# A change to a kernel

A Trainium2 kernel in raw Bass. Each change is traced through the code before it is run; then its result is given, and at the end why.

## The inputs

From the reference program:

~~~python
kernel_name = 'mk_seq_postln_d2_jaxref_r8_01b096'
~~~

The reference program's inputs, by name, type and shape:

~~~text
L0_attn_hidden: float32 [2, 1024, 128]
L0_attn_Wk: float32 [128, 128]
L0_attn_Wv: float32 [128, 128]
L0_attn_Wr: float32 [128, 128]
L0_attn_Wo: float32 [128, 128]
L0_attn_time_decay: float32 [128]
L0_attn_time_first: float32 [128]
L0_attn_time_mix_key: float32 [128]
L0_attn_time_mix_value: float32 [128]
L0_attn_time_mix_receptance: float32 [128]
L0_ffn_kernel: bfloat16 [128, 128]
L0_ffn_input_scale: float32 [1]
L0_ffn_kernel_scale: float32 [1]
L0_ffn_bias: bfloat16 [128]
L1_attn_W_in: float32 [512, 128]
L1_attn_conv_w: float32 [256, 4]
L1_attn_conv_b: float32 [256]
L1_attn_k_ssm: float32 [256, 512]
L1_attn_D_skip: float32 [256]
L1_attn_W_out: float32 [128, 256]
L1_ffn_w_r1: float32 [128, 32]
L1_ffn_b_r1: float32 [32]
L1_ffn_w_r2: float32 [32, 8]
L1_ffn_b_r2: float32 [8]
L1_ffn_w_h1: float32 [128, 32]
L1_ffn_b_h1: float32 [32]
L1_ffn_w_h2: float32 [32, 1]
L1_ffn_b_h2: float32 [1]
L1_ffn_expert_w1: float32 [8, 256, 64]
L1_ffn_expert_b1: float32 [8, 64]
L1_ffn_expert_w2: float32 [8, 64, 384]
L1_ffn_expert_b2: float32 [8, 384]
L1_ffn_w_s1: float32 [256, 64]
L1_ffn_b_s1: float32 [64]
L1_ffn_w_s2: float32 [64, 384]
L1_ffn_b_s2: float32 [384]
L1_ffn_shared_weight: float32 []
L1_ffn_w_f1: float32 [128, 256]
L1_ffn_b_f1: float32 [256]
L1_ffn_w_f2: float32 [256, 128]
L1_ffn_b_f2: float32 [128]
L1_ffn_integration_weight: float32 [128]
L1_ffn_mu: float32 [128]
~~~

## The kernel

This version passes the check below. Parts that the changes do not touch are left out, as marked.

~~~python
from contextlib import ExitStack
import numpy as np
import concourse.bass as bass
from concourse import mybir
ALU = mybir.AluOpType
ACT = mybir.ActivationFunctionType
F32 = mybir.dt.float32
BF16 = mybir.dt.bfloat16
U32 = mybir.dt.uint32
P = 128
BATCH = 2
SEQ = 1024
WIN = 256
CHUNKS = SEQ // WIN
TOK = BATCH * WIN
TILES = TOK // P
HALVES = WIN // P
INNER = 256
CC = INNER // P
TAPS = 4
KLEN = 512
EXPERTS = 8
HID = 64
PAIRS = EXPERTS * HID // P
CTRL = 3 * P
ROUNDS = 2
RING = 4
LIVE = 3
HU = PAIRS + 1
BETA, GATE, ALPHA = 1, 2, 0
SEATS = (0, 7, 1, 2, 3, 4, 5, 6)
TILES_HM = 2 * PAIRS - 1
# ... lines 33 to 39 stand in the diff
DT = 0.1
RATIO_TOP = 60.0
LN2 = float(np.log(2.0))
V_TD, V_TF, V_MIX, V_BF1, V_BE1, V_BS1, V_BR1, V_BH1 = 0, 1, 2, 5, 7, 11, 12, 13
V_MU, V_IW, V_BS2, V_BF2 = 14, 15, 16, 19
V_PM3 = 20
V_ALL = 23
W_K, W_V, W_R, W_O = 0, P, 2 * P, 3 * P
W_A = 4 * P
W_IN, W_OUT = 0, 2 * INNER
W_B = W_OUT + CC * P
W_R1, W_H1 = 0, RHID
W_RH = 2 * RHID
W_F1 = 0
W_F2 = W_F1 + 2 * P
W_E1 = W_F2 + 2 * P
W_S1 = W_E1 + 2 * EXPERTS * HID
W_E2 = W_S1 + 2 * P
W_C = W_E2 + PAIRS * CTRL
R_CONV = 0
R_ALL = INNER
B_SIN, B_SK, B_SW, B_BH2 = range(4)
# ... lines 62 to 67 left out
C_PM = C_RANK + EXPERTS
# ... lines 69 to 71 left out
def constants():
    c = np.zeros((P, C_ALL), np.float32)
    c[:, C_ID:C_ID + P] = np.eye(P)
    t = np.arange(WIN)
    freqs = np.concatenate([np.arange(0, WIN, 2), np.arange(1, WIN, 2)])
    angle = np.pi * np.outer(2 * freqs + 1, t).astype(np.float64) / (2 * WIN)
    fwd = np.concatenate([np.cos(angle), -np.sin(angle)]).T
    inv = np.concatenate([np.cos(angle), -np.sin(angle)]) / WIN
    c[:, C_FWD:C_INV] = fwd.reshape(HALVES, P, 2 * WIN).transpose(1, 0, 2).reshape(P, -1)
    c[:, C_INV:C_EG] = inv.reshape(4, P, WIN).transpose(1, 0, 2).reshape(P, -1)
    for g in range(PAIRS):
        c[:, C_EG + g] = EXPERTS - np.repeat(SEATS[2 * g:2 * g + 2], HID)
    c[:, C_E24] = EXPERTS - np.arange(P) % EXPERTS
    c[:, C_RANK:C_PM] = EXPERTS - np.arange(EXPERTS)
    for part in range(3):
        c[part * EXPERTS:(part + 1) * EXPERTS, C_PM + part] = 1.0
    s = np.zeros((EXPERTS, S_ALL), np.float32)
# ... lines 89 to 121 left out
        ins = dve.tensor_scalar(dst[:, j, :], y[:, j, :], mv[:, j, 0:1], rstd[:, j:j + 1], ALU.subtract, ALU.mult)
# ... lines 123 to 128 left out
def two_layers(nc, x_tok, x_feat, vecs, bias8, rows, bcast, biasE, w_a, w_b, k_time, d_skip, w_c, w64, w32, const, consts, out):
    ds = bass.ds
    with ExitStack() as keep:
        def sb(name, shape, dt=F32, stack=keep):
            return stack.enter_context(nc.sbuf_tensor(name, shape, dt))
        def ps(name, shape, dt=F32, stack=keep):
            return stack.enter_context(nc.psum_tensor(name, shape, dt))
        def sem(name):
            return keep.enter_context(nc.semaphore(name))
# ... lines 138 to 140 left out
                pe.matmul(dst.rearrange("p (h c) -> p h c", h=HALVES), ones3, rowsplit[:, R_CONV:R_CONV + INNER].unsqueeze(1).to_broadcast([3, HALVES, INNER]),
                          start=True, stop=False)
            at = dst[:, h * INNER:(h + 1) * INNER]
            for tap in range(TAPS):
                ins = pe.matmul(at, h2w[:, n, h * P + tap:h * P + tap + P], wconv[:, tap, :], start=False, stop=(h == HALVES - 1 and tap == TAPS - 1))
            return ins
        def project_gate(pe, dst, n):
            return pe.matmul(dst.rearrange("p (b t) -> p b t", b=BATCH), wb[:, W_IN + INNER + (n - BATCH) * P:][:, 0:P],
                             h2w[:, :, TAPS - 1:TAPS - 1 + WIN], start=True, stop=True)
        def keep_piece(act, src, c, n):
            if n < BATCH:
                return act.activation(xtm[:, ds(c, 1), n * HALVES:(n + 1) * HALVES, :].rearrange("p a h c -> p (a h) c"),
                                      src.rearrange("p (h c) -> p h c", h=HALVES), ACT.Silu)
            return act.activation(zs[:, ds(c, 1), n - BATCH, :].rearrange("p a t -> p (a t)"), src, ACT.Silu)
        vec = sb("vec", [P, V_ALL])
        cst = sb("cst", [P, C_ALL])
        cstb = sb("cstb", [EXPERTS, S_ALL], BF16)
        bcs = sb("bcs", [P, B_ALL])
        ident = cst[:, C_ID:C_ID + P]
        ones3 = cstb[0:3, S_ONE:S_ALL]
        neghalf = sb("neghalf", [P, TILES])
        rowsplit = sb("rowsplit", [3, R_ALL], BF16)
# ... lines 163 to 169 stand in the diff
        xtm = sb("xtm", [P, CHUNKS, TILES, INNER])
        zs = sb("zs", [P, CHUNKS, CC, TOK])
        spec = sb("spec", [P, 2, 2, 2, INNER])
        SPN = BATCH * INNER
        abc = sb("abc", [P, 3, 2, 2, SPN])
        tt = sb("tt", [P, 2, SPN])
        ys = sb("ys", [P, CC, TOK])
        normB = [sb(f"{n}B", [P, TILES, w] if w > 1 else [P, TILES]) for n, w in (("stats", 6), ("mv", 2), ("ve", 1), ("rstd", 1))]
        fwd_done = sem("fwd_done")
        prod_done = sem("prod_done")
        Z_ready = sem("Z_ready")
        inv_done = sem("inv_done")
        gate_done = sem("gate_done")
        out_done = sem("out_done")
        res_read = sem("res_read")
        b_var = sem("b_var")
        b_rstd = sem("b_rstd")
        x3_ready = sem("x3_ready")
        b_steps = sem("b_steps")
        bsteps = Steps(None, b_steps)
        def forward_half(pe, c, e, banks, ahead=0):
# ... lines 191 to 287 left out
        with ExitStack() as st:
# ... lines 289 to 302 left out
            bef = sb("bef", [3 * EXPERTS, CTRL], F32, st)
            parts = sb("parts", [3 * EXPERTS, 3, max(R_ALL, CTRL)], BF16, st)
            kt = wc[:, BATCH * (1 + SEQ):BATCH * (1 + SEQ) + KLEN // P * INNER].rearrange("p (k c) -> p k c", c=INNER)
            dskip = sb("dskip", [1, INNER], F32, st)
            q32 = sb("q32", [P, TOK], F32, st)
            qm = sb("qm", [P, TOK], F32, st)
# ... lines 309 to 312 left out
            ksb = sb("ksb", [P, TOK], F32, st)
            vsb = sb("vsb", [P, TOK], F32, st)
            thr = sb("thr", [P, TOK], F32, st)
            expo = sb("expo", [P, 3, TOK], F32, st)
            e2v = sb("e2v", [P, TOK], F32, st)
            dif = sb("dif", [P, TOK], F32, st)
            dn = e2v
            rwkv = sb("rwkv", [P, TOK], F32, st)
# ... lines 321 to 325 left out
            xbf = sb("xbf", [P, TOK], BF16, st)
            xq = sb("xq", [P, TOK], BF16, st)
# ... lines 328 to 330 left out
            def round_fp8(steps, src, dst, tmp, r):
# ... lines 332 to 336 left out
                over = float(np.float32(3.4028234e38) / np.float32(464.0))
# ... lines 338 to 400 left out
            def _(sp):
                sp.dma_start(vec[:, :], vecs).then_inc(vec_in, 16)
# ... lines 403 to 408 left out
                sp.dma_start(wrh[:, :], w_c[:, 0:W_RH]).then_inc(c_in, 16)
                sp.dma_start(ws2[:, :], w64).then_inc(c_in, 16)
                sp.dma_start(w32s[:, :], w32).then_inc(c_in, 16)
# ... lines 412 to 416 left out
            def _(act):
                act.dma_start(hT[:, :, 1:1 + WIN], x_feat[:, :, 0:WIN]).then_inc(first_in, 16)
                act.dma_start(cstb[:, :], consts).then_inc(consts_in, 16)
                act.dma_start(rowf[:, :], rows.partition_broadcast(3)).then_inc(row_in, 16)
                for part in range(3):
                    act.dma_start(bef[part * EXPERTS:(part + 1) * EXPERTS, :], biasE).then_inc(consts_in, 16)
# ... lines 423 to 425 left out
                act.dma_start(cst[:, :], const).then_inc(consts_in, 16)
                act.wait_ge(vec_in, 2 * 16)
                act.activation(der[:, DTD:DTD + 1], vec[:, V_TD:V_TD + 1], ACT.Exp).then_inc(decay_exp, 1)
# ... lines 429 to 433 left out
                def scaled(y, dst, scratch, ready):
                    stats, mv, ve, rstd, shift = scratch
                    for j in range(TILES):
                        ins = act.activation(dst[:, j, :], y[:, j, :], ACT.Identity, scale=rstd[:, j:j + 1], bias=shift[:, j:j + 1])
# ... lines 438 to 443 left out
                def one(c):
                    if valid(c):
# ... lines 446 to 449 left out
                        act.activation(der[:, DEXP:DEXP + 1], vec[:, V_TD:V_TD + 1], ACT.Exp)
# ... lines 451 to 453 left out
                    if valid(c):
# ... lines 455 to 458 left out
                        act.activation(expo[:, 2, :], dif[:, :], ACT.Relu, scale=-1.0, bias=der[:, DTOP:DTOP + 1]).then_inc(relu_ready, 1)
                        act.wait_ge(relu_ready, c + 1)
                        act.activation(expo[:, 2, :], expo[:, 2, :], ACT.Exp, scale=-1.0, bias=der[:, DTOP:DTOP + 1]).then_inc(exp_out, 1)
# ... lines 462 to 626 left out
            def _(dve):
                s = Steps(dve, setup)
                dve.wait_ge(vec_in, 2 * 16)
                s.link(dve.tensor_scalar(der[:, DOM:DOM + 3], vec[:, V_MIX:V_MIX + 3], -1.0, 1.0, ALU.mult, ALU.add))
                for q in range(3):
                    for k, scale in enumerate((vec[:, V_MIX + q:V_MIX + q + 1], der[:, DOM + q:DOM + q + 1])):
# ... lines 633 to 657 left out
                def maxima(c):
# ... lines 659 to 665 left out
                    dve.scalar_tensor_tensor(pair(dif[:, :]), pair(ksb[:, :]), vec[:, V_TF:V_TF + 1], prev(mx, c), ALU.add, ALU.subtract).then_inc(dif_ready, 1)
# ... lines 667 to 707 left out
                def one(c):
# ... lines 709 to 726 left out
                    if c == CHUNKS:
                        products(dve, 0, 0, (psk, psv))
                        rounded(c - 1)
                        split(bef[:, :], be2split[0:3 * EXPERTS, :], cst[:, C_PM:C_PM + 3], late_split)
# ... lines 731 to 741 left out
                split(rowf[:, :], rowsplit[:, :], vec[:, V_PM3:V_PM3 + 3], bias_split)
# ... lines 743 to 747 left out
        with ExitStack() as s2:
            buf = lambda name, shape, dt=F32: s2.enter_context(nc.sbuf_tensor(name, shape, dt))
            twice = lambda name, shape, dt=F32: [buf(f"{name}{p}", shape, dt) for p in range(2)]
            scal = buf("scal", [P, 6])
            half = buf("half", [P, CTRL // P])
            iwh = buf("iwh", [P, 2])
            identb = buf("identb", [P, P], BF16)
            spare = buf("spare", [1, NJ])
            cpair = buf("cpair", [P, 2, LIVE, TOK])
            ohT = buf("ohT", [P, 2, TOK], BF16)
            idxm = buf("idxm", [P, 2, TOK], BF16)
            g1 = buf("g1", [RHID + 1, TOK])
            lg = buf("lg", [P, TILES, EXPERTS])
            top = buf("top", [P, TILES, 8])
            won = buf("won", [P, 2, TILES, EXPERTS])
            ranks = buf("ranks", [P, 2, TILES])
            lower = buf("lower", [P, TILES])
            topb = twice("topb", [P, TILES, 2], BF16)
            gap = twice("gap", [P, TILES])
            tg = twice("tg", [P, TILES])
            h = buf("h", [P, PAIRS, TOK])
            hsh = buf("hsh", [P, TOK])
            hm = buf("hm", [P, RING_HM, TOK])
            sps = twice("sps", [P, SLOTS, TOK])
            gts = twice("gts", [P, SLOTS, TOK])
            al = buf("al", [P, SLOTS, TOK])
            base = buf("base", [P, TOK])
# ... lines 775 to 781 stand in the diff
            x3T = lambda c: xtm[:, c, 0:2, :].rearrange("p a t -> p (a t)")
            idx = lambda c: xtm[:, c, 2:4, :].rearrange("p a t -> p (a t)").bitcast(BF16).rearrange("p (k t) -> p k t", k=2)
            xs = lambda c: zs[:, c, 0, :]
            vs = lambda c: zs[:, c, 1, :]
            Xb = [s2.enter_context(nc.psum_tensor(f"specbank{i}", [P, 512], F32)) for i in range(2)]
            Yb = [s2.enter_context(nc.psum_tensor(f"timebank{i}", [P, 512], F32)) for i in range(2)]
            ring = [s2.enter_context(nc.psum_tensor(f"ring{i}", [P, 512], F32)) for i in range(RING)]
            S = {n: sem("m_" + n) for n in (
                "scal_set sw_tanh ident_cast picked gap_ready tg_ready full kept hm_ready xn_ready "
                "refined y_turned c_var c_rstd out_ready out_sent oh_ready biases_doubled one_set steps").split()}
            block = s2.enter_context(nc.Block())
            def order(turn, route_hidden, logits, spread, hidden, pair, shared, tail, forward, inverse, project_out, turn_back):
                def hiddens(j, lo=0, hi=HU):
                    for e in range(lo, hi):
                        hidden(j, e)
                def beta(j):
                    pair(j, BETA)
# ... lines 799 to 805 stand in the diff
                route_hidden(0)
                hiddens(0)
                logits(0)
                forward(1, 1)
                spread(0)
                beta(0)
# ... lines 812 to 823 stand in the diff
                hidden(1, HU - 1)
                route_hidden(1)
                beta(1)
                logits(1)
                pair(1, ALPHA)
                shared(1, ALPHA)
                forward(2, 1)
                spread(1)
                hiddens(2)
                pair(1, GATE)
# ... lines 834 to 845 stand in the diff
                route_hidden(2)
                hiddens(3)
                logits(2)
                pair(2, GATE)
                spread(2)
                tail_around(2, lambda: forward(3, 1))
                beta(3)
                hiddens(4)
                pair(3, GATE)
                beta(4)
                tail_around(3, lambda: shared(4, ALPHA))
                pair(4, ALPHA)
                inverse(3, 0)
                inverse(3, 1)
                project_out(3)
# ... lines 861 to 873 stand in the diff
                hiddens(6)
                pair(5, GATE)
                beta(6)
                tail_around(5, lambda: shared(6, ALPHA))
                pair(6, ALPHA)
                hiddens(7)
                pair(6, GATE)
                beta(7)
                tail_around(6, lambda: shared(7, ALPHA))
                pair(7, ALPHA)
                turn_back(6)
# ... lines 885 to 894 stand in the diff
            def numbers():
                table = {}
                def count(*key):
                    table[key] = len(table) + 1
                def spread(c):
                    for k in range(4):
                        count("spread", c, k)
                def pair(j, part, half=None):
                    count("ctl", j, 1, part, half)
                    count("ctl", j, 2, part, half)
                def shared(j, *some):
                    for part in some:
                        count("ctl", j, 0, part, None)
                skip = lambda *key: None
                order(lambda c: count("turn", c), lambda c: count("route", c), lambda c: count("logits", c), spread, lambda j, e: count("hid", j, e),
                      pair, shared, lambda j, what, half=None: count("tail", j, what, half), skip, skip, skip, skip)
                return table
            N = numbers()
            def last_of(j, slot):
                return N["ctl", j, slot, ALPHA if slot == 0 and JOBS[j][1] else GATE, None]
            def part_of(half):
                return slice(0, TOK) if half is None else slice(half * WIN, (half + 1) * WIN)
# ... lines 917 to 926 left out
            def _(sp):
                sp.dma_start(be2split[HID:HID + 3 * EXPERTS, :], be2split[0:3 * EXPERTS, :]).then_inc(S["biases_doubled"], 16)
# ... lines 929 to 937 left out
            def _(pool):
# ... lines 939 to 946 left out
                pool.memset(g1[RHID:RHID + 1, :], 1.0).then_inc(S["one_set"], 1)
# ... lines 948 to 953 left out
            @block.tensor
            def _(pe):
                turned_back = [0]
                inverses = [1]
                def bank(n):
                    after(pe, S["kept"], n - RING)
                    return ring[n % RING]
                def turn(c):
                    dst = bank(N["turn", c])
                    pe.wait_ge(x3_ready, c + 1)
                    for q in range(TILES):
                        ins = pe.transpose(dst[:, q * P:(q + 1) * P], xall[:, c * TILES + q, :], ident)
                    ins.then_inc(S["full"], 1)
                def route_hidden(c):
                    dst = bank(N["route", c])
                    pe.wait_ge(S["kept"], N["turn", c])
                    pe.matmul(dst[0:RHID, :], wrh[:, W_R1:W_R1 + RHID], x3T(c), start=True, stop=True).then_inc(S["full"], 1)
                def logits(c):
                    dst = bank(N["logits", c])
                    pe.wait_ge(S["kept"], N["route", c])
                    if c == 0:
# ... lines 975 to 981 stand in the diff
                        pe.wait_ge(S["ident_cast"], 1)
                    pe.wait_ge(S["picked"], c + 1)
                    for k in range(3):
                        dst = bank(N["spread", c, k])
                        for q in range(TILES):
                            if k < 2:
                                ins = pe.matmul(dst[:, q * P:(q + 1) * P], topb[c % 2][:, q, k:k + 1].to_broadcast([P, P]), identb[:, :], start=True, stop=True)
                                continue
                            for lo, seated in ((0, 0), (HID, 1)):
                                ins = pe.matmul(dst[lo:lo + HID, q * P:(q + 1) * P], topb[c % 2][:, q, seated:seated + 1].to_broadcast([P, HID]), identb[:, :],
                                                start=True, stop=True)
                        ins.then_inc(S["full"], 1)
                    dst = bank(N["spread", c, 3])
                    pe.wait_ge(S["tg_ready"], c + 1)
                    for q in range(TILES):
                        ins = pe.matmul(dst[:, q * P:(q + 1) * P], tg[c % 2][:, q:q + 1].to_broadcast([P, P]), ident, start=True, stop=True)
                    ins.then_inc(S["full"], 1)
                def hidden(j, e):
                    c, rnd = JOBS[j]
                    if e == 0 and rnd == 1:
                        pe.wait_ge(S["refined"], state_job(c) + 1)
                    at = W_S1 if e == 0 else W_E1 + (e - 1) * P
                    more = P if e == 0 else EXPERTS * HID
                    dst = bank(N["hid", j, e])
# ... lines 1006 to 1008 left out
                    ins.then_inc(S["full"], 1)
                def pair(j, part, half=None):
                    c, rnd = JOBS[j]
                    at = part_of(half)
                    first, second = bank(N["ctl", j, 1, part, half]), bank(N["ctl", j, 2, part, half])
                    cols = slice(part * P, (part + 1) * P)
                    if j == 0:
                        pe.wait_ge(S["biases_doubled"], 16)
                    pe.wait_ge(S["oh_ready"], c + 1)
                    pe.matmul(first[:, at], be2split[0:3 * EXPERTS, cols], ohT[0:3 * EXPERTS, c % 2, at], start=True, stop=False)
                    pe.matmul(second[:, at], be2split[HID:HID + 3 * EXPERTS, cols], ohT[HID:HID + 3 * EXPERTS, c % 2, at], start=True, stop=False)
                    pe.wait_ge(S["hm_ready"], TILES_HM * j + 1)
                    for dst, lo in ((first, 0), (second, HID)):
                        pe.matmul(dst[:, at], wc[lo:lo + HID, W_E2 + part * P:W_E2 + (part + 1) * P], hm[lo:lo + HID, seat(j, MIXED), at], start=False, stop=False)
                    for dst, made in ((first, 0), (second, PAIRS)):
                        for g in range(1, PAIRS):
                            pe.wait_ge(S["hm_ready"], TILES_HM * j + g + (1 if made == 0 else PAIRS))
                            w = W_E2 + g * CTRL + part * P
                            ins = pe.matmul(dst[:, at], wc[:, w:w + P], hm[:, seat(j, made + g - 1), at], start=False, stop=(g == PAIRS - 1))
                        ins.then_inc(S["full"], 1)
                def shared(j, *some):
                    pe.wait_ge(S["kept"], N["hid", j, 0])
                    for part in some:
                        dst = bank(N["ctl", j, 0, part, None])
                        lo = HID if part == GATE else 0
                        pe.matmul(dst[:, :], ws2[lo:lo + HID, part * P:(part + 1) * P], hsh[lo:lo + HID, :], start=True, stop=True).then_inc(S["full"], 1)
                def tail(j, what, half=None):
                    at = part_of(half)
                    dst = bank(N["tail", j, what, half])
                    if what == "f1a":
                        pe.wait_ge(S["xn_ready"], j + 1 + (half or 0))
                        ins = pe.matmul(dst[:, at], wc[:, W_F1:W_F1 + P], xn[:, at], start=True, stop=True)
# ... lines 1041 to 1054 stand in the diff
                def inverse(c, cc):
                    if cc == 0:
                        pe.wait_ge(res_read, c)
                        inverses[0] += 1
                    else:
                        pe.wait_ge(gate_done, CC * c)
                        after(pe, S["out_ready"], turned_back[0])
                    inverse_half(pe, c, cc, Yb[cc])
                def project_out(c):
                    project_block(pe, c, Yb[0])
                def turn_back(j, half=None):
                    pe.wait_ge(S["refined"], j + 1 + (half or 0))
                    if half is None:
                        dst, tiles = Yb[1], range(TILES)
                        pe.wait_ge(gate_done, CC * inverses[0])
                        after(pe, S["out_ready"], turned_back[0])
                        turned_back[0] += 1
                    else:
                        dst, tiles = Xb[half], range(half * HALVES, (half + 1) * HALVES)
                        pe.wait_ge(prod_done, 2 * CHUNKS)
                    for q in tiles:
                        ins = pe.transpose(dst[:, q * P:(q + 1) * P], base[:, q * P:(q + 1) * P], ident)
                    ins.then_inc(S["y_turned"], 1)
                pe.wait_ge(c_in, 4 * 16)
                order(turn, route_hidden, logits, spread, hidden, pair, shared, tail, forward, inverse, project_out, turn_back)
            @block.scalar
            def _(act):
                def bank(n):
                    act.wait_ge(S["full"], n)
                    return ring[n % RING]
                def turn(c):
                    src = bank(N["turn", c])
                    act.activation(x3T(c), src[:, :], ACT.Copy).then_inc(S["kept"], 1)
                def route_hidden(c):
                    src = bank(N["route", c])
                    act.activation(g1[0:RHID, :], src[0:RHID, :], ACT.Gelu, bias=vec[0:RHID, V_BR1:V_BR1 + 1]).then_inc(S["kept"], 1)
                def logits(c):
                    src = bank(N["logits", c])
                    after(act, S["picked"], c)
                    act.activation(lg[:, :, :].rearrange("p j e -> p (j e)"), src[:, 0:TILES * EXPERTS], ACT.Copy).then_inc(S["kept"], 1)
                def spread(c):
                    act.wait_ge(S["gap_ready"], c + 1)
                    act.activation(tg[c % 2][:, :], gap[c % 2][:, :], ACT.Tanh, scale=0.5).then_inc(S["tg_ready"], 1)
                    for k in range(2):
                        src = bank(N["spread", c, k])
                        act.activation(idx(c)[:, k, :], src[:, :], ACT.Copy).then_inc(S["kept"], 1)
                    if c >= 2:
                        act.wait_ge(S["hm_ready"], TILES_HM * JOBS.index((c - 2, 1)) + 1)
                    src = bank(N["spread", c, 2])
                    act.activation(idxm[:, c % 2, :], src[:, :], ACT.Copy).then_inc(S["kept"], 1)
                    act.wait_ge(S["scal_set"], 1)
                    if c >= LIVE:
                        act.wait_ge(S["xn_ready"], JOBS.index((c - LIVE, 1)) + 1)
                    src = bank(N["spread", c, 3])
                    act.activation(cpair[:, 0, c % LIVE, :], src[:, :], ACT.Identity, scale=scal[:, HSW:HSW + 1], bias=scal[:, HSW:HSW + 1])
                    act.activation(cpair[:, 1, c % LIVE, :], src[:, :], ACT.Identity, scale=scal[:, NSW:NSW + 1], bias=scal[:, HSW:HSW + 1]).then_inc(S["kept"], 1)
                def hidden(j, e):
                    src = bank(N["hid", j, e])
                    if e == 0:
                        if j > 0:
                            act.wait_ge(S["full"], last_of(j - 1, 0))
                        act.activation(hsh[:, :], src[:, :], ACT.Gelu, bias=vec[:, V_BS1:V_BS1 + 1]).then_inc(S["kept"], 1)
                    else:
                        if e == 1:
                            after(act, S["hm_ready"], TILES_HM * j)
                        act.activation(h[:, e - 1, :], src[:, :], ACT.Gelu, bias=vec[:, V_BE1 + e - 1:V_BE1 + e]).then_inc(S["kept"], 1)
                def experts(j, slot, part, half=None):
                    p = j % 2
                    at = part_of(half)
                    if (slot, part) == (1, BETA):
                        after(act, S["xn_ready"], j - 1)
                    if (slot, part) == (1, ALPHA) and j == 1:
                        after(act, S["xn_ready"], earlier(j, 1))
                    src = bank(N["ctl", j, slot, part, half])
                    if part == BETA:
                        act.activation(sps[p][:, slot, :], src[:, :], ACT.Softplus).then_inc(S["kept"], 1)
                    else:
                        dst = gts[p] if part == GATE else al
                        act.activation(dst[:, slot, at], src[:, at], ACT.Tanh, scale=0.5).then_inc(S["kept"], 1)
                def pair(j, part, half=None):
                    experts(j, 1, part, half)
                    experts(j, 2, part, half)
                def shared(j, *some):
                    p = j % 2
                    for part in some:
                        if part == ALPHA:
                            after(act, S["xn_ready"], earlier(j, 1))
                        src = bank(N["ctl", j, 0, part, None])
                        if part == BETA:
                            act.activation(sps[p][:, 0, :], src[:, :], ACT.Softplus, bias=vec[:, V_BS2 + 1:V_BS2 + 2]).then_inc(S["kept"], 1)
                            act.activation(spare[:, j:j + 1], scal[0:1, 0:1], ACT.Gelu)
                        else:
                            dst = gts[p] if part == GATE else al
                            act.activation(dst[:, 0, :], src[:, :], ACT.Tanh, scale=0.5, bias=half[:, part:part + 1]).then_inc(S["kept"], 1)
                def tail(j, what, half=None):
                    at = part_of(half)
                    src = bank(N["tail", j, what, half])
                    if what in ("f1a", "f1b"):
# ... lines 1153 to 1159 stand in the diff
                    else:
                        act.activation(hl[:, at], src[:, at], ACT.Tanh, scale=0.5, bias=scal[:, BH2:BH2 + 1]).then_inc(S["kept"], 1)
                skip = lambda *key: None
                act.activation(scal[:, TSW:TSW + 1], bcs[:, B_SW:B_SW + 1], ACT.Tanh, scale=0.5).then_inc(S["sw_tanh"], 1)
                act.wait_ge(S["scal_set"], 1)
                order(turn, route_hidden, logits, spread, hidden, pair, shared, tail, skip, skip, skip, skip)
            @block.vector
            def _(dve):
                s = Steps(dve, S["steps"])
                def pick(c):
                    dve.wait_ge(S["kept"], N["logits", c])
                    for q in range(TILES):
                        s.go(dve.max(top[:, q, :], lg[:, q, :]))
                    s.wait()
                    s.go(dve.tensor_tensor(gap[c % 2][:, :], top[:, :, 0], top[:, :, 1], ALU.subtract))
                    rank = cst[:, C_RANK:C_RANK + EXPERTS].unsqueeze(1).to_broadcast([P, TILES, EXPERTS])
                    every = lambda a: a.unsqueeze(2).to_broadcast([P, TILES, EXPERTS])
                    s.go(dve.tensor_tensor(won[:, 0, :, :], lg[:, :, :], every(top[:, :, 0]), ALU.is_equal))
                    s.link(dve.tensor_tensor(won[:, 1, :, :], lg[:, :, :], every(top[:, :, 1]), ALU.is_equal))
                    s.link(dve.tensor_tensor(won[:, :, :, :], won[:, :, :, :], rank.unsqueeze(1).to_broadcast([P, 2, TILES, EXPERTS]), ALU.mult))
                    s.link(dve.tensor_reduce(ranks[:, 0, :], won[:, 0, :, :], mybir.AxisListType.X, ALU.max))
                    s.link(dve.tensor_tensor(won[:, 0, :, :], won[:, 1, :, :], every(ranks[:, 0, :]), ALU.not_equal))
# ... lines 1182 to 1188 left out
                def choices(c):
                    dve.wait_ge(S["kept"], N["spread", c, 2])
                    if c >= 2:
                        dve.wait_ge(S["full"], last_of(JOBS.index((c - 2, 1)), 2))
                    dve.tensor_scalar(ohT[:, c % 2, :], idxm[:, c % 2, :], cst[:, C_E24:C_E24 + 1], None, ALU.is_equal).then_inc(S["oh_ready"], 1)
                def mask(j, g, picked, k):
                    n = TILES_HM * j + k - RING_HM
                    if n >= 0:
                        dve.wait_ge(S["full"], last_of(n // TILES_HM, 1 if n % TILES_HM < MIXED else 2))
                    dve.wait_ge(S["kept"], N["hid", j, g + 1])
# ... lines 1199 to 1218 left out
                def post_beta(j):
                    c, rnd = JOBS[j]
                    sp, gp = sps[j % 2], gts[j % 2]
                    s.link(dve.tensor_scalar(dmx[:, :], state(j), -1.0, vec[:, V_MU:V_MU + 1], ALU.mult, ALU.add))
                    if rnd == 0:
                        dve.wait_ge(S["kept"], N["ctl", j, 2, BETA, None])
                        s.link(dve.tensor_tensor(sp[:, 1:3, :], sp[:, 1:3, :], alike(dmx[:, :]).to_broadcast([P, 2, TOK]), ALU.mult))
                        s.go(dve.tensor_tensor(sp[:, 1:3, :], sp[:, 1:3, :], weights(j), ALU.mult))
                        dve.wait_ge(S["kept"], N["ctl", j, 0, GATE, None])
# ... lines 1228 to 1232 left out
                    else:
                        dve.wait_ge(S["kept"], N["ctl", j, 0, BETA, None])
                        s.link(dve.tensor_tensor(sp[:, :, :], sp[:, :, :], alike(dmx[:, :]).to_broadcast([P, SLOTS, TOK]), ALU.mult))
                def post_alpha(j):
                    sp, gp = sps[j % 2], gts[j % 2]
                    v = alike(vs(JOBS[j][0])).to_broadcast([P, SLOTS, TOK])
                    dve.wait_ge(S["kept"], max(N["ctl", j, slot, ALPHA, None] for slot in range(SLOTS)))
# ... lines 1240 to 1244 left out
                def post_alpha_slots(j):
                    sp, gp = sps[j % 2], gts[j % 2]
                    for slot in range(SLOTS):
                        dve.wait_ge(S["kept"], N["ctl", j, slot, ALPHA, None])
                        s.link(dve.scalar_tensor_tensor(al[:, slot, :], al[:, slot, :], 1.0, vs(JOBS[j][0]), ALU.add, ALU.mult))
                        s.link(dve.scalar_tensor_tensor(sp[:, slot, :], al[:, slot, :], 0.5, sp[:, slot, :], ALU.mult, ALU.add))
                        if slot:
                            s.go(dve.tensor_tensor(sp[:, slot, :], sp[:, slot, :], weights(j)[:, slot - 1, :], ALU.mult))
                        else:
                            s.link(dve.scalar_tensor_tensor(gp[:, 0, :], gp[:, 0, :], 1.0, sp[:, 0, :], ALU.add, ALU.mult))
                            s.go(dve.scalar_tensor_tensor(gp[:, 0, :], gp[:, 0, :], scal[:, SWDT:SWDT + 1], state(j), ALU.mult, ALU.add))
                def post_gate(j, half=None):
                    sp, gp = sps[j % 2], gts[j % 2]
                    at = part_of(half)
                    s.wait()
                    dve.wait_ge(S["kept"], N["ctl", j, 1, GATE, half])
                    s.link(dve.scalar_tensor_tensor(gp[:, 1, at], gp[:, 1, at], 1.0, sp[:, 1, at], ALU.add, ALU.mult))
                    s.go(dve.scalar_tensor_tensor(gp[:, 1, at], gp[:, 1, at], 0.5 * DT, gp[:, 0, at], ALU.mult, ALU.add))
                def post_last(j, half=None):
                    sp, gp = sps[j % 2], gts[j % 2]
                    at = part_of(half)
# ... lines 1266 to 1277 stand in the diff
                    else:
                        dve.tensor_tensor(base[:, at], f2e[:, at], base[:, at], ALU.add).then_inc(S["refined"], 1)
                def turned(j, half):
                    src = Yb[1] if half is None else Xb[half]
                    some = slice(0, TILES) if half is None else slice(half * HALVES, (half + 1) * HALVES)
                    stats, mv, ve, rstd = normC
                    scratch = stats[:, some, :], mv[:, some, :], ve[:, some], rstd[:, some]
                    c, k = JOBS[j][0], rounds_done(j) + (half or 0)
                    y = src[:, :].rearrange("p (q d) -> p q d", q=TILES)[:, some, :]
                    return k, y, xall[:, c * TILES:(c + 1) * TILES, :][:, some, :], scratch
                def finish_stats(j, half=None):
                    k, y, dst, scratch = turned(j, half)
                    dve.wait_ge(S["y_turned"], k + 1)
                    variance(dve, s, y, scratch, S["c_var"])
                def finish_norm(j, half=None):
                    k, y, dst, scratch = turned(j, half)
                    dve.wait_ge(S["c_rstd"], k + 1)
                    normalise(dve, s, y, dst, scratch, S["out_ready"])
                def finish(j):
                    finish_stats(j)
                    finish_norm(j)
                dve.tensor_copy(identb[:, :], ident).then_inc(S["ident_cast"], 1)
                s.go(dve.tensor_scalar(half[:, :], vec[:, V_BS2:V_BS2 + 3], 0.5, None, ALU.mult))
                s.link(dve.tensor_scalar(iwh[:, 0:1], vec[:, V_IW:V_IW + 1], 0.5, None, ALU.mult))
                s.go(dve.tensor_tensor(iwh[:, 1:2], vec[:, V_BF2:V_BF2 + 1], iwh[:, 0:1], ALU.mult))
# ... lines 1303 to 1386 left out
                refine(6)
                post_alpha_slots(7)
                dve.wait_ge(S["y_turned"], rounds_done(6) + 1)
                start_base(7)
                for b in range(BATCH):
                    post_gate(7, b)
                    post_last(7, b)
                finish_stats(6)
                refine(7, 0)
                finish_norm(6)
                refine(7, 1)
                finish_stats(7, 0)
                finish_norm(7, 0)
                finish_stats(7, 1)
                finish_norm(7, 1)
_ARGS = ("x_tok", "x_feat", "vecs", "bias8", "rows", "bcast", "biasE", "w_a", "w_b", "k_time", "d_skip", "w_c", "w64", "w32", "const", "consts")
def layouts(i):
    f = {k.replace("L0_attn_", "a_").replace("L0_ffn_", "q_").replace("L1_attn_", "m_").replace("L1_ffn_", "e_"): np.asarray(v) for k, v in i.items()}
    x = f["a_hidden"]
    def col(v):
        c = np.zeros((P, 1), np.float32)
        c[:v.size, 0] = v
# ... lines 1409 to 1415 stand in the diff
                            f["e_b_h2"].ravel(), f["m_conv_w"].T.ravel()])
    w_b = np.concatenate([f["m_W_in"].T, f["m_W_out"].T.reshape(CC, P, P).transpose(1, 0, 2).reshape(P, -1)], 1)
    e1 = f["e_expert_w1"][list(SEATS)].transpose(1, 0, 2).reshape(2, P, EXPERTS * HID)
    s1 = f["e_w_s1"].reshape(2, P, HID)
    w_c = np.concatenate([f["e_w_r1"], f["e_w_h1"], f["e_w_f1"], f["e_w_f2"].reshape(2, P, P).transpose(1, 0, 2).reshape(P, -1),
                          e1[0], e1[1], s1[0], s1[0], s1[1], s1[1], f["e_expert_w2"][list(SEATS)].reshape(PAIRS, P, CTRL).transpose(1, 0, 2).reshape(P, -1)], 1)
    const, consts = constants()
    return {
        "x_tok": x, "x_feat": x.transpose(2, 0, 1), "vecs": vecs, "bias8": np.concatenate([f["q_kernel"], f["q_bias"].reshape(1, P)]),
# ... lines 1425 to 1431 stand in the diff
    from concourse.bass_utils import run_bass_kernel_spmd
    nc = bacc.Bacc("TRN2", target_bir_lowering=False, num_devices=1)
    arrays, args = {}, []
    placed = layouts(inputs)
    for name in _ARGS:
        a = np.ascontiguousarray(placed[name])
        arrays[f"in_{name}"] = a
        args.append(nc.dram_tensor(f"in_{name}", a.shape, mybir.dt.from_np(a.dtype), kind="ExternalInput").ap())
    args.append(nc.dram_tensor("out", (BATCH, SEQ, P), F32, kind="ExternalOutput").ap())
    two_layers(nc, *args)
    r = run_bass_kernel_spmd(nc, [arrays], core_ids=[0])
    return r.results[0]["out"]
~~~

## The check

Each version is built for the chip and then run in the instruction-level simulator with its race detector on. The run must end, and the outputs must be finite and agree with the reference within bounds. A version can fail by a data race, a semaphore race, a deadlock, NaN or inf, wrong values, a read of memory that it has not written, or a refusal by the build. The simulator fills memory that was never written with NaN and refuses most reads of bytes that still belong to an earlier tile.

## Change 1, to the kernel above

~~~diff
--- before.py
+++ after.py
@@ -33,7 +33,8 @@
 RING_HM = 12
 JOBS = ((0, 0), (0, 1), (1, 0), (2, 0), (1, 1), (3, 0), (2, 1), (3, 1))
 NJ = len(JOBS)
-TAIL = ("f1a", "f1b", "h1", "f2", "halt")
+TAIL = ("h1", "f1a", "f1b", "halt", "f2")
+HIGH = P - 32
 SLOTS = 3
 RHID = 32
 EPS = 1e-5
@@ -163,7 +164,7 @@
         be2split = sb("be2split", [P, CTRL], BF16)
         wrh = sb("wrh", [P, W_RH])
         ws2 = sb("ws2", [P, CTRL])
-        w32s = sb("w32s", [RHID + 1, EXPERTS + P])
+        w32s = sb("w32s", [P, EXPERTS + P])
         wout = sb("wout", [P, CC * P])
         wc = sb("wc", [P, W_C])
         xall = sb("xall", [P, CHUNKS * TILES, P])
@@ -775,7 +776,7 @@
             dmx = buf("dmx", [P, TOK])
             xn = buf("xn", [P, TOK])
             hf = buf("hf", [P, 2, TOK])
-            hh = buf("hh", [RHID, TOK])
+            hh = buf("hh", [P, TOK])
             f2e = buf("f2e", [P, TOK])
             hl = buf("hl", [P, TOK])
             normC = [buf(f"{n}C", [P, TILES, w] if w > 1 else [P, TILES]) for n, w in (("stats", 6), ("mv", 2), ("ve", 1), ("rstd", 1))]
@@ -799,7 +800,7 @@
                     shared(j, BETA, GATE)
                 def tail_around(j, fill):
                     for what in TAIL:
-                        if what == "f2":
+                        if what == "halt":
                             fill()
                         tail(j, what)
                 turn(0)
@@ -812,12 +813,12 @@
                 pair(0, GATE)
                 inverse(1, 0)
                 inverse(1, 1)
+                tail(0, "h1")
                 tail(0, "f1a")
                 tail(0, "f1b")
-                tail(0, "h1")
+                tail(0, "halt")
+                project_out(1)
                 tail(0, "f2")
-                project_out(1)
-                tail(0, "halt")
                 forward(2, 0)
                 hiddens(1, 0, HU - 1)
                 turn(1)
@@ -834,12 +835,12 @@
                 inverse(2, 0)
                 inverse(2, 1)
                 beta(2)
+                tail(1, "h1")
                 tail(1, "f1a")
                 tail(1, "f1b")
                 project_out(2)
-                tail(1, "h1")
+                tail(1, "halt")
                 tail(1, "f2")
-                tail(1, "halt")
                 forward(3, 0)
                 turn(2)
                 turn_back(1)
@@ -861,13 +862,13 @@
                 pair(4, GATE)
                 turn(3)
                 route_hidden(3)
+                tail(4, "h1")
+                logits(3)
                 tail(4, "f1a")
-                logits(3)
                 tail(4, "f1b")
-                tail(4, "h1")
+                tail(4, "halt")
                 tail(4, "f2")
                 hiddens(5)
-                tail(4, "halt")
                 spread(3)
                 turn_back(4)
                 beta(5)
@@ -885,10 +886,10 @@
                 pair(7, GATE, 0)
                 pair(7, GATE, 1)
                 for b in range(BATCH):
-                    for what in ("f1a", "f1b", "h1"):
+                    for what in TAIL[:3]:
                         tail(7, what, b)
                 for b in range(BATCH):
-                    for what in ("f2", "halt"):
+                    for what in TAIL[3:]:
                         tail(7, what, b)
                 for b in range(BATCH):
                     turn_back(7, b)
@@ -975,7 +976,7 @@
                         pe.wait_ge(S["one_set"], 1)
                     for q in range(TILES):
                         at = dst[:, q * EXPERTS:(q + 1) * EXPERTS]
-                        ins = pe.matmul(at, g1[:, q * P:(q + 1) * P], w32s[:, 0:EXPERTS], start=True, stop=True)
+                        ins = pe.matmul(at, g1[:, q * P:(q + 1) * P], w32s[0:RHID + 1, 0:EXPERTS], start=True, stop=True)
                     ins.then_inc(S["full"], 1)
                 def spread(c):
                     if c == 0:
@@ -1041,14 +1042,14 @@
                     elif what == "f1b":
                         ins = pe.matmul(dst[:, at], wc[:, W_F1 + P:W_F1 + 2 * P], xn[:, at], start=True, stop=True)
                     elif what == "h1":
-                        ins = pe.matmul(dst[0:RHID, at], wrh[:, W_H1:W_H1 + RHID], xn[:, at], start=True, stop=True)
+                        ins = pe.matmul(dst[HIGH:P, at], wrh[:, W_H1:W_H1 + RHID], xn[:, at], start=True, stop=True)
                     elif what == "f2":
                         pe.wait_ge(S["kept"], N["tail", j, "f1b", half])
                         pe.matmul(dst[:, at], wc[:, W_F2:W_F2 + P], hf[:, 0, at], start=True, stop=False)
                         ins = pe.matmul(dst[:, at], wc[:, W_F2 + P:W_F2 + 2 * P], hf[:, 1, at], start=False, stop=True)
                     else:
                         pe.wait_ge(S["kept"], N["tail", j, "h1", half])
-                        ins = pe.matmul(dst[:, at], w32s[0:RHID, EXPERTS:EXPERTS + P], hh[:, at], start=True, stop=True)
+                        ins = pe.matmul(dst[:, at], w32s[HIGH:P, EXPERTS:EXPERTS + P], hh[HIGH:P, at], start=True, stop=True)
                     ins.then_inc(S["full"], 1)
                 def forward(c, e):
                     forward_half(pe, c, e, Xb)
@@ -1153,7 +1154,7 @@
                         q = int(what == "f1b")
                         act.activation(hf[:, q, at], src[:, at], ACT.Gelu, bias=vec[:, V_BF1 + q:V_BF1 + q + 1]).then_inc(S["kept"], 1)
                     elif what == "h1":
-                        act.activation(hh[:, at], src[0:RHID, at], ACT.Gelu, bias=vec[0:RHID, V_BH1:V_BH1 + 1]).then_inc(S["kept"], 1)
+                        act.activation(hh[HIGH:P, at], src[HIGH:P, at], ACT.Gelu, bias=vec[HIGH:P, V_BH1:V_BH1 + 1]).then_inc(S["kept"], 1)
                     elif what == "f2":
                         after(act, S["refined"], j)
                         act.activation(f2e[:, at], src[:, at], ACT.Identity, scale=iwh[:, 0:1], bias=iwh[:, 1:2]).then_inc(S["kept"], 1)
@@ -1266,12 +1267,12 @@
                     dve.wait_ge(S["kept"], N["ctl", j, 2, GATE, half])
                     s.link(dve.scalar_tensor_tensor(gp[:, 2, at], gp[:, 2, at], 1.0, sp[:, 2, at], ALU.add, ALU.mult))
                     if j > 0:
-                        dve.wait_ge(S["full"], N["tail", j - 1, "h1", None])
+                        dve.wait_ge(S["full"], N["tail", j - 1, "f1b", None])
                     dve.scalar_tensor_tensor(xn[:, at], gp[:, 2, at], 0.5 * DT, gp[:, 1, at], ALU.mult, ALU.add).then_inc(S["xn_ready"], 1)
                 def refine(j, half=None):
                     c, rnd = JOBS[j]
                     at = part_of(half)
-                    dve.wait_ge(S["kept"], N["tail", j, "halt", half])
+                    dve.wait_ge(S["kept"], N["tail", j, "f2", half])
                     s.link(dve.scalar_tensor_tensor(f2e[:, at], hl[:, at], 1.0, f2e[:, at], ALU.add, ALU.mult))
                     if rnd == 0:
                         dve.tensor_tensor(xs(c), f2e[:, :], x3T(c), ALU.add).then_inc(S["refined"], 1)
@@ -1409,7 +1410,7 @@
         return c
     vecs = np.concatenate([col(f["a_time_decay"]), col(f["a_time_first"]), col(f["a_time_mix_key"]), col(f["a_time_mix_value"]),
                            col(f["a_time_mix_receptance"]), f["e_b_f1"].reshape(2, P).T, f["e_expert_b1"][list(SEATS)].reshape(PAIRS, P).T,
-                           np.concatenate([f["e_b_s1"], f["e_b_s1"]]).reshape(P, 1), col(f["e_b_r1"]), col(f["e_b_h1"]),
+                           np.concatenate([f["e_b_s1"], f["e_b_s1"]]).reshape(P, 1), col(f["e_b_r1"]), np.tile(f["e_b_h1"], P // RHID).reshape(P, 1),
                            col(f["e_mu"]), col(f["e_integration_weight"]), f["e_b_s2"].reshape(3, P).T, col(f["e_b_f2"]), np.eye(P, 3, dtype=np.float32)], 1)
     rows = f["m_conv_b"].ravel()
     bcast = np.concatenate([f["q_input_scale"].ravel(), f["q_kernel_scale"].ravel(), f["e_shared_weight"].reshape(1),
@@ -1425,7 +1426,8 @@
         "rows": rows, "bcast": bcast, "biasE": f["e_expert_b2"],
         "w_a": np.concatenate([f["a_Wk"], f["a_Wv"], f["a_Wr"], f["a_Wo"]], 1), "w_b": w_b, "k_time": f["m_k_ssm"].T,
         "d_skip": f["m_D_skip"].reshape(1, INNER), "w_c": w_c, "w64": np.concatenate([f["e_w_s2"], f["e_w_s2"]], 0),
-        "w32": np.concatenate([np.concatenate([f["e_w_r2"], f["e_b_r2"].reshape(1, EXPERTS)], 0), np.pad(np.repeat(f["e_w_h2"], P, 1), ((0, 1), (0, 0)))], 1), "const": const, "consts": consts.astype(f["q_kernel"].dtype),
+        "w32": np.concatenate([np.concatenate([f["e_w_r2"], f["e_b_r2"].reshape(1, EXPERTS), np.zeros((P - RHID - 1, EXPERTS), np.float32)], 0),
+                               np.concatenate([np.zeros((HIGH, P), np.float32), np.repeat(f["e_w_h2"], P, 1)], 0)], 1), "const": const, "consts": consts.astype(f["q_kernel"].dtype),
     }
 def kernel(**inputs):
     import concourse.bacc as bacc
~~~

### Trace

1. The diff, hunk by hunk.
- `TAIL` becomes `("h1", "f1a", "f1b", "halt", "f2")`, and `HIGH = P - 32` = 96 is new.
- `w32s` goes from `[RHID + 1, 136]` to `[P, 136]`; `hh` goes from `[32, TOK]` to `[P, TOK]`.
- `tail_around` runs `fill()` before `halt` instead of before `f2`.
- In `order`, jobs 0, 1 and 4 issue `h1` first and `halt` before `f2`; job 7 uses `TAIL[:3]` and `TAIL[3:]`.
- `logits` reads `w32s[0:RHID + 1, 0:EXPERTS]`.
- PE `h1` writes `dst[96:128]`; PE `halt` contracts over partitions 96..127 of `w32s` and `hh`.
- ACT `h1` reads and writes partitions 96..127, with its bias from `vec[96:128]`.
- `post_last` waits for `full` at the `f1b` number of job j-1; `refine` waits for `kept` at `f2`.
- Host: the `e_b_h1` column is tiled four times, and `w32` is padded to 128 rows.

2. Shapes and space. `w32` is now two blocks joined along columns. The left one has 32 + 1 + 95 = 128 rows of 8, the right one 96 + 32 = 128 rows of 128. The result is [128, 136], equal to `w32s`, and the whole-tensor DMA `sp.dma_start(w32s[:, :], w32)` fills rows 0..127. Partition count alone grew for `w32s` and `hh`; bytes per partition are unchanged, so space closes.

3. Are the partition-96 operands legal? For `h1`, `dst[HIGH:P, at]` starts at PSUM partition 96 with 32 output columns, which is column tile 96. For `halt`, `w32s[HIGH:P, ...]` and `hh[HIGH:P, at]` both start at 96, row tile 96. The Trainium skill on TensorE permits start partitions 0/32/64/96. ACT reads `src[HIGH:P]` and writes `hh[HIGH:P]`, and its bias comes from the same partitions. The bias column is `np.tile(f["e_b_h1"], 4)`, so rows 96..127 hold the 32 values in order. Rows 96..127 of the right `w32` block hold `e_w_h2`. Values and legality close.

4. Numbering. `numbers()` runs the same `order`, so `N["tail", ...]` follows the new sequence on both PE and ACT. `bank(n)` on PE waits for `kept` n-4 and ACT waits for `full` n; the pairing stays one to one. `f2` waits for `kept` of `f1b`, issued earlier; `halt` waits for `kept` of `h1`, issued earlier. No cycle appears here.

5. Does `refine` still see both `hl` and `f2e`? `kept` is raised by ACT in order, and `f2` now carries the higher number, so `kept >= N["tail", j, "f2", half]` covers `halt`. That closes.

6. Is overwriting `xn` safe? `post_last(j)` waits for `full >= N["tail", j-1, "f1b"]`. The readers of `xn` are `h1`, `f1a` and `f1b`, in that order now, and the Trainium skill's TensorE page states that matmuls complete in program order. `f1b` is the last reader, so the write-after-read side closes.

7. Is reading `xn` safe? The writer is DVE: `dve.scalar_tensor_tensor(xn[:, at], ...).then_inc(S["xn_ready"], 1)`. The only PE wait printed for it is `if what == "f1a": pe.wait_ge(S["xn_ready"], j + 1 + (half or 0))`. No hunk touches that line. The `h1` branch holds just the matmul with `xn[:, at]` as moving operand. `h1` used to run after `f1a`, inheriting its wait; now it runs first. Does another wait stand in?

8. Test on job 7, where both queues are printed. PE order: `pair(7, GATE, 0)`, `pair(7, GATE, 1)`, then `tail(7, "h1", 0)`. Call the first pair's slots n and n+1, the second's n+2 and n+3; `h1` half 0 is n+4. Its `bank` wait is `kept >= n`, meaning ACT has copied slot 1 GATE of half 0. DVE's `post_last(7, 0)` first waits for `kept` of `N["ctl", 7, 2, GATE, 0]` = n+1, then runs a `s.link` op, then writes `xn[:, 0:256]`. So `h1` may start one bank copy and two DVE ops earlier than the value it needs. Besides the `bank` waits, the waits inside `pair(7, GATE, ...)` are `oh_ready` and `hm_ready`, both raised before gating. An earlier `turn_back(6)` waits for `refined`, raised by `refine(6)`, which precedes `post_gate(7, 0)` on DVE. None covers the write.

9. Half 1 of job 7: after half 0, `f1a` has waited for `xn_ready >= 8`. `tail(7, "h1", 1)` reads `xn[:, 256:512]`, needing 9, and waits only for `kept` at its own number minus 4, that is `pair(7, GATE, 1)`'s second copy. DVE's write still follows that copy unordered. The same gap stands.

10. Job 0: `h1` follows `inverse(1, 0)` and `inverse(1, 1)`, which wait for `res_read >= 1` and `gate_done >= 2`, marks of the sequence-mixing work on chunk 0. The bank wait is four numbers back, at or before BETA/GATE copies. Whether the left-out DVE order or `inverse_half` happens to order `xn` there is not shown. In the middle, job 5's `h1` follows `beta(6)`, whose `hm_ready` waits depend on unseen DVE order. Job 7 needs neither.

11. `hl` reuse: ACT `halt` now precedes the `after(act, S["refined"], j)` inside `f2`, which guarded it against `refine(j-1)` reading `hl`. `h1` no longer needs `xn_ready`, yet `f1a` does and precedes `halt` on PE, so `halt`'s `full` follows `post_last(j)`. For job 7 `refine(6)` precedes that on DVE. For others the DVE order is left out; no finding rests on it.

12. Forecast. The legality and layout moves hold. The fault that stands is the lost ordering of `xn` between DVE's write and PE's `h1` read, plain in job 7 on printed lines and likely in earlier jobs. Nothing orders the pair, so a race report is expected. A read of still-unwritten `xn` in job 0, or stale values, is the less likely first symptom.

Verdict before the run: it fails with a data race (chance of passing: 3 in 100).

### Result

The version failed with a data race.

~~~text
RaceCondition: Single-core race (core 0)
WRITE(xn) without proper synchronization with prior op READ(xn) which is PE instruction #305, but this WRITE is only synchronized with PE instructions through #288.
Prior Instruction I-1224 :  PE Matmult wait:S[m_kept]>=15 out=[dt.float32@ring3_set+49152:[[512, 32], [1, 512]]] in=[dt.float32@xn_set:[[512, 128], [1, 512]], dt.float32@wrh_set+32:[[64, 128], [1, 32]]] start_tensor_calc=True stop_tensor_calc=True tile_size=(128, 32) tile_position=(0, 96)  update:S[m_full]++1
Current Instruction I-2619 : DVE TensorScalarPtr wait:S[m_steps]>=33 out=[dt.float32@xn_set:[[512, 128], [1, 512]]] in=[dt.float32@gts0_set+1024:[[1536, 128], [1, 512]], 0.05, dt.float32@gts0_set+512:[[1536, 128], [1, 512]]] op0=AluOpType.mult reverse0=False op1=AluOpType.add reverse1=False apply_transpose=False is_tensor_scalar_addr=False is_scalar_tensor_tensor=True is_tensor_tensor_scan=False negate_second_output=False  update:S[m_xn_ready]++1
~~~

## Trying a fix

Step 7 found it. PE #305 (I-1224) is job 0's `h1`, number 19 on `ring3`, waiting only for `m_kept>=15`. DVE I-2619 is `post_last(0)`'s `xn` write, ordered through PE #288. ACT `halt` likewise lost its preceding `refined` guard for `hl`, the slip in step 11.

~~~diff
--- before.py
+++ after.py
@@ -1037,6 +1037,7 @@
                     at = part_of(half)
                     dst = bank(N["tail", j, what, half])
+                    if what == "h1":
+                        pe.wait_ge(S["xn_ready"], j + 1 + (half or 0))
                     if what == "f1a":
-                        pe.wait_ge(S["xn_ready"], j + 1 + (half or 0))
                         ins = pe.matmul(dst[:, at], wc[:, W_F1:W_F1 + P], xn[:, at], start=True, stop=True)
                     elif what == "f1b":
@@ -1160,4 +1161,5 @@
                         act.activation(f2e[:, at], src[:, at], ACT.Identity, scale=iwh[:, 0:1], bias=iwh[:, 1:2]).then_inc(S["kept"], 1)
                     else:
+                        after(act, S["refined"], j)
                         act.activation(hl[:, at], src[:, at], ACT.Tanh, scale=0.5, bias=scal[:, BH2:BH2 + 1]).then_inc(S["kept"], 1)
                 skip = lambda *key: None
~~~

`h1` now waits for its `xn`, and `f1a` and `f1b` follow it on PE; job 7 waits for 8, then 9. Both waits take the queue positions they had before the change, so a new deadlock is unlikely. `hl` is guarded again. The partition-96 operands have not yet been run to the end, which leaves some risk in values. Chance of passing: 90 in 100.

The patched version passed the check.

The run confirms the `xn` wait at `h1`, and that the partition-96 layout gives values within bounds; the patched version was not run on a chip. The added `refined` wait was not tested alone, and whether job 4 needs it rests on left-out DVE order: "the slip in step 11" overstates a step that says "no finding rests on it". It adds more order than was shown to be needed.

## Why change 1 failed

The code and the message give the rule: where no barrier lies between them, a semaphore must order a DVE write before a PE read. Before the change `f1a` ran first, so `h1` and `f1b` inherited its wait from their place behind it on the PE queue. A chip would be harmed too: the Trainium skill's overview says the engines run in parallel unless a semaphore lies between them, so `h1` could take old or unwritten `xn`.

The trace in hindsight. Steps 7 and 8 decided it: the unmoved wait and the missing substitute. The trace proved the gap on job 7; the message names job 0, which step 10 left open with "is not shown". The message settles that nothing there orders the pair.

Step 8 is false in "one bank copy and two DVE ops earlier". After `kept` reaches n, `post_gate(7, 0)` still runs two ops and `post_last(7, 0)` two, the last of them the write of `xn`; so there are four DVE ops besides the copy. Step 6 closes the write-after-read side only for the readers of job j-1: the reported pair is job 0's write after job 0's own early `h1` read. Step 11 is false in "`h1` no longer needs `xn_ready`": it still needs it and had lost the wait.

Step 11 left `hl` open for jobs other than 7. Printed PE lines already order some of them: `hidden(1, 0)` waits for `refined` 1 before job 1's tail. For job 4 the printed PE waits reach only `refined` 3, so its order rests on left-out DVE lines. The patched version waits in `halt` for every job from 1 on, and the run does not show whether that wait was needed.

To carry over. When a change reorders several readers of one buffer on an engine, check which reader carries the wait for the producer, and whether that wait, or another that covers the write, still comes before every reader in every unrolled order.
